# A change to a kernel

A Trainium2 kernel in Tile. Each change is traced through the code before it is run; then its result is given, and at the end why.

## The inputs

From the reference program:

~~~python
kernel_name = 'mk_decoder_preln_d2_seqx_r8_1fea44'
~~~

The reference program's inputs, by name, type and shape:

~~~text
x: float32 [4, 256, 256]
ctx_1024: float32 [4, 256, 128]
L0_attn_Wq: float32 [256, 256]
L0_attn_Wk: float32 [64, 256]
L0_attn_Wv: float32 [64, 256]
L0_attn_Wo: float32 [256, 256]
L0_xattn_in_proj_w: float32 [256, 128]
L0_xattn_conv_w: float32 [256, 1, 4]
L0_xattn_conv_b: float32 [256]
L0_xattn_x_proj_w: float32 [40, 256]
L0_xattn_dt_proj_w: float32 [256, 8]
L0_xattn_dt_proj_b: float32 [256]
L0_xattn_A_log: float32 [256, 16]
L0_xattn_D: float32 [256]
L0_ffn_gate_w: float32 [704, 256]
L0_ffn_up_w: float32 [704, 256]
L0_ffn_down_w: float32 [256, 704]
L0_ffn_gate_s: float32 [704]
L0_ffn_up_s: float32 [704]
L0_ffn_down_s: float32 [256]
L1_attn_w_qkv: float32 [3072, 256]
L1_attn_w_o: float32 [256, 2048]
L1_attn_qn_g: float32 [128]
L1_attn_qn_b: float32 [128]
L1_attn_kn_g: float32 [128]
L1_attn_kn_b: float32 [128]
L1_xattn_in_proj_w: float32 [256, 128]
L1_xattn_conv_w: float32 [256, 4]
L1_xattn_conv_b: float32 [256]
L1_xattn_x_proj_w: float32 [40, 256]
L1_xattn_dt_proj_w: float32 [256, 8]
L1_xattn_dt_proj_b: float32 [256]
L1_xattn_A_log: float32 [256, 16]
L1_xattn_D: float32 [256]
L1_ffn_Wr: float32 [32, 256]
L1_ffn_br: float32 [32]
L1_ffn_W1: float32 [32, 128, 256]
L1_ffn_W2: float32 [32, 256, 128]
L1_ffn_Ws1: float32 [256, 256]
L1_ffn_Ws2: float32 [256, 256]
~~~

## The kernel

This version passes the check below.

~~~python
import math
from contextlib import ExitStack
import concourse.bass as bass
import concourse.tile as tile
from concourse import mybir
from concourse.masks import make_identity
from concourse._compat import with_exitstack
F32 = mybir.dt.float32
AF = mybir.ActivationFunctionType
ALU = mybir.AluOpType
AX = mybir.AxisListType
P = 128
B, S, HID = 4, 256, 256
NT = B * S // P
TOK = B * S
M_CONVW, M_CONVB, M_DTB, M_D, M_ALOG, M_COLS = 0, 8, 10, 12, 14, 46
P_GATES, P_UPS, P_COLS = 2 * M_COLS, 2 * M_COLS + 6, 2 * M_COLS + 12
R_DOWNS, R_BR, R_QG, R_QB, R_KG, R_KB, R_COLS = 0, 256, 288, 416, 544, 672, 800
C_COS0, C_SIN0, C_MASK0, C_COS1, C_SIN1, C_MASK1, C_COLS = 0, 64, 128, 512, 768, 1024, 1408
INTER = 704
NIC = 6
NH1, NKV1, D1 = 16, 4, 128
NE, EM = 32, 128
NEG = -1.0e30
SOFTCAP = 30.0
E_LOW = math.exp(-SOFTCAP)
@with_exitstack
def decoder_kernel(
    ctx: ExitStack,
    tc: tile.TileContext,
    x_in: bass.AP,
    ctx_in: bass.AP,
    params: bass.AP,
    rows: bass.AP,
    consts: bass.AP,
    wqkv0_in: bass.AP,
    wo0_in: bass.AP,
    m0_inproj: bass.AP,
    m0_xproj: bass.AP,
    m0_dtproj: bass.AP,
    gate_in: bass.AP,
    up_in: bass.AP,
    down_in: bass.AP,
    wqkv1_in: bass.AP,
    wo1_in: bass.AP,
    m1_inproj: bass.AP,
    m1_xproj: bass.AP,
    m1_dtproj: bass.AP,
    wr_in: bass.AP,
    w1_in: bass.AP,
    w2_in: bass.AP,
    ws1_in: bass.AP,
    ws2_in: bass.AP,
    out: bass.AP,
):
    nc = tc.nc
    mm = nc.tensor.matmul
    cpool = ctx.enter_context(tc.tile_pool(name="cpool", bufs=1))
    small = ctx.enter_context(tc.tile_pool(name="small", bufs=4))
    work = ctx.enter_context(tc.tile_pool(name="work", bufs=2))
    psum = []
    def ps():
        return psum[-1].tile([P, 512], F32, tag="ps", name="ps")
    x = cpool.tile([P, NT, HID], F32, name="x")
    x_tok = x_in.rearrange("(t p) d -> p t d", p=P)
    cst = cpool.tile([P, C_COLS], F32, name="cst")
    par = cpool.tile([P, P_COLS], F32, name="par")
    row = cpool.tile([P, R_COLS], F32, name="row")
    ctxT = cpool.tile([P, TOK], F32, name="ctxT")
    wqkv1 = cpool.tile([P, 2, 3072], F32, name="wqkv1")
    mw = []
    for l in range(2):
        mw.append(
            (
                cpool.tile([P, 256], F32, name=f"inproj{l}"),
                cpool.tile([P, 2, 40], F32, name=f"xproj{l}"),
                cpool.tile([8, 256], F32, name=f"dtproj{l}"),
            )
        )
    y1 = cpool.tile([P, 2, TOK], F32, name="y1")
    ident = cpool.tile([P, P], F32, name="ident")
    make_identity(nc, ident)
    nhalf = cpool.tile([P, 24], F32, name="nhalf")
    nc.gpsimd.memset(nhalf, -0.5)
    dpool = ctx.enter_context(tc.tile_pool(name="dpool", bufs=1, space=bass.MemoryType.DRAM))
    for b in range(B):
        nc.sync.dma_start(out=x[:, 2 * b : 2 * b + 2, :], in_=x_tok[:, 2 * b : 2 * b + 2, :])
    nc.scalar.dma_start(out=cst, in_=consts)
    nc.scalar.dma_start(out=ctxT, in_=ctx_in)
    nc.scalar.dma_start(out=par, in_=params)
    for l, src in enumerate(((m0_inproj, m0_xproj, m0_dtproj), (m1_inproj, m1_xproj, m1_dtproj))):
        for dst, s in zip(mw[l], src):
            nc.scalar.dma_start(out=dst, in_=s)
    nc.scalar.dma_start(out=row, in_=rows.to_broadcast([P, R_COLS]))
    def ln_stats(srcs):
        n = len(srcs)
        mv = small.tile([P, n, 2], F32, tag="ln_mv", name="ln_mv")
        for i, s in enumerate(srcs):
            st = small.tile([P, 6], F32, tag="ln_st", name="ln_st")
            nc.vector.bn_stats(st, s)
            nc.vector.bn_aggr(mv[:, i, :], st)
        rs = small.tile([P, n], F32, tag="ln_rs", name="ln_rs")
        nc.vector.tensor_scalar(rs, mv[:, :, 1], 1e-5, None, ALU.add)
        nc.gpsimd.tensor_tensor(rs, rs, nhalf[:, 0:n], ALU.pow)
        return mv, rs
    def ln_transposed(b, dst):
        mv, rs = ln_stats([x[:, 2 * b + c, :] for c in range(2)])
        pt = ps()
        for c in range(2):
            xn = work.tile([P, HID], F32, tag="xn", name="xn")
            nc.vector.tensor_scalar(
                xn, x[:, 2 * b + c, :], mv[:, c, 0:1], rs[:, c : c + 1], ALU.subtract, ALU.mult
            )
            for f in range(2):
                nc.tensor.transpose(
                    pt[:, f * 256 + c * P : f * 256 + (c + 1) * P], xn[:, f * P : (f + 1) * P], ident
                )
        nc.scalar.copy(dst, pt.rearrange("p (f t) -> p f t", f=2))
    def mamba_core(l, fp, sp, psm, psy):
        def ps_m():
            return psm.tile([P, 512], F32, tag="psm", name="psm")
        inproj, xproj, dtproj = mw[l]
        o = l * M_COLS
        y = y_all[l]
        u = fp.tile([P, 2, TOK], F32, tag="u", name="u")
        dt = fp.tile([P, 2, TOK], F32, tag="dt", name="dt")
        du = fp.tile([P, 2, TOK], F32, tag="du", name="du")
        xdbl = fp.tile([40, TOK], F32, tag="xdbl", name="xdbl")
        negA = fp.tile([P, 32], F32, tag="negA", name="negA")
        bc = [dpool.tile([32, 512], F32, name=f"bc{l}{bp}") for bp in range(2)]
        for c in range(2):
            xp = fp.tile([P, B, S + 3], F32, tag="xp", name="xp")
            nc.gpsimd.memset(xp[:, :, 0:3], 0.0)
            for bp in range(2):
                pi = ps_m()
                mm(
                    pi,
                    lhsT=inproj[:, c * P : (c + 1) * P],
                    rhs=ctxT[:, bp * 512 : (bp + 1) * 512],
                    start=True,
                    stop=True,
                )
                nc.scalar.copy(
                    xp[:, 2 * bp : 2 * bp + 2, 3 : S + 3], pi.rearrange("p (b t) -> p b t", b=2)
                )
            cv = fp.tile([P, B, S], F32, tag="cv", name="cv")
            w = o + M_CONVW + 4 * c
            nc.vector.tensor_scalar(cv, xp[:, :, 0:S], par[:, w : w + 1], None, ALU.mult)
            for k in range(1, 4):
                nc.vector.scalar_tensor_tensor(
                    cv, xp[:, :, k : k + S], par[:, w + k : w + k + 1], cv, ALU.mult, ALU.add
                )
            nc.scalar.activation(
                u[:, c, :],
                cv.rearrange("p b t -> p (b t)"),
                AF.Silu,
                bias=par[:, o + M_CONVB + c : o + M_CONVB + c + 1],
            )
        for bp in range(2):
            cols = slice(bp * 512, (bp + 1) * 512)
            px = ps_m()
            for c in range(2):
                mm(px[0:40, :], lhsT=xproj[:, c, :], rhs=u[:, c, cols], start=(c == 0), stop=(c == 1))
            nc.scalar.copy(xdbl[:, cols], px[0:40, :])
            nc.sync.dma_start(out=bc[bp], in_=xdbl[8:40, cols])
        nc.scalar.preload_act_table_set("natural_log_exp_and_others")
        nc.scalar.activation(negA, par[:, o + M_ALOG : o + M_ALOG + 32], AF.Exp)
        nc.vector.tensor_scalar(negA, negA, -1.0, None, ALU.mult)
        for c in range(2):
            for bp in range(2):
                cols = slice(bp * 512, (bp + 1) * 512)
                bias = par[:, o + M_DTB + c : o + M_DTB + c + 1]
                pd = ps_m()
                mm(pd, lhsT=dtproj[:, c * P : (c + 1) * P], rhs=xdbl[0:8, cols], start=True, stop=True)
                e = fp.tile([P, 512], F32, tag="sp_e", name="sp_e")
                z = dt[:, c, cols]
                nc.vector.tensor_scalar(z, pd, bias, None, ALU.add)
                nc.vector.scalar_tensor_tensor(e, z, -1.0, z, ALU.mult, ALU.min)
                nc.vector.tensor_scalar(z, z, 0.0, None, ALU.max)
                nc.scalar.activation(e, e, AF.Exp)
                e1 = fp.tile([P, 512], F32, tag="sp_e1", name="sp_e1")
                nc.vector.tensor_scalar(e1, e, 1.0, None, ALU.add)
                lg = fp.tile([P, 512], F32, tag="sp_lg", name="sp_lg")
                nc.scalar.activation(lg, e1, AF.Ln)
                nc.vector.scalar_tensor_tensor(e, e1, 1.0, e, ALU.subtract, ALU.subtract)
                nc.vector.tensor_sub(lg, lg, e)
                nc.vector.tensor_add(z, z, lg)
                nc.vector.tensor_mul(du[:, c, cols], z, u[:, c, cols])
        for bp in range(2):
            cols = slice(bp * 512, (bp + 1) * 512)
            yps = [psy.tile([P, 512], F32, tag=f"y{c}", name=f"yps{c}") for c in range(2)]
            for ng in range(8):
                bt = sp.tile([P, 2, 512], F32, tag="bt", name="bt", bufs=3)
                ct = sp.tile([P, 2, 512], F32, tag="ct", name="ct", bufs=3)
                for dst, r in ((bt, 2 * ng), (ct, 16 + 2 * ng)):
                    nc.sync.dma_start(
                        out=dst,
                        in_=bc[bp][r : r + 2, :].unsqueeze(0).to_broadcast([P, 2, 512]),
                    )
                for c in range(2):
                    da = das[n_da[0] % 3]
                    n_da[0] += 1
                    dtv = dt[:, c, cols].rearrange("p (s t) -> p s t", s=2)
                    for i in range(2):
                        a = c * 16 + 2 * ng + i
                        nc.scalar.activation(
                            da[:, 2 * i : 2 * i + 2, 1:S],
                            dtv[:, :, 1:S],
                            AF.Exp,
                            scale=negA[:, a : a + 1],
                        )
                    h = sp.tile([P, 2, 512], F32, tag="h", name="h")
                    nc.vector.tensor_mul(
                        h, bt, du[:, c, cols].unsqueeze(1).to_broadcast([P, 2, 512])
                    )
                    hf = h.rearrange("p i t -> p (i t)")
                    nc.vector.tensor_tensor_scan(
                        hf, da.rearrange("p s t -> p (s t)"), hf, 0.0, ALU.mult, ALU.add
                    )
                    nc.vector.tensor_mul(h, h, ct)
                    for i in range(2):
                        mm(
                            yps[c],
                            lhsT=ident,
                            rhs=h[:, i, :],
                            start=(ng == 0 and i == 0),
                            stop=(ng == 7 and i == 1),
                        )
            for c in range(2):
                nc.vector.scalar_tensor_tensor(
                    y[:, c, cols],
                    u[:, c, cols],
                    par[:, o + M_D + c : o + M_D + c + 1],
                    yps[c],
                    ALU.mult,
                    ALU.add,
                )
    def mamba_gate(l, b):
        mv, rs = ln_stats([x[:, 2 * b + c, :] for c in range(2)])
        nb = small.tile([P, 2], F32, tag="g_nb", name="g_nb")
        nc.vector.scalar_tensor_tensor(nb, mv[:, :, 0], -1.0, rs, ALU.mult, ALU.mult)
        pt = ps()
        for c in range(2):
            sz = work.tile([P, S], F32, tag="sz", name="sz")
            nc.scalar.activation(
                sz, x[:, 2 * b + c, :], AF.Silu, bias=nb[:, c : c + 1], scale=rs[:, c : c + 1]
            )
            yg = work.tile([P, S], F32, tag="yg", name="yg")
            nc.gpsimd.tensor_mul(yg, y_all[l][:, c, b * S : (b + 1) * S], sz)
            for lh in range(2):
                nc.tensor.transpose(
                    pt[:, lh * 256 + c * P : lh * 256 + (c + 1) * P],
                    yg[:, lh * P : (lh + 1) * P],
                    ident,
                )
        xb = x[:, 2 * b : 2 * b + 2, :]
        nc.vector.tensor_add(xb, xb, pt.rearrange("p (t d) -> p t d", t=2))
    stage_a = ctx.enter_context(ExitStack())
    front = stage_a.enter_context(tc.tile_pool(name="front", bufs=1))
    scan = stage_a.enter_context(tc.tile_pool(name="scan", bufs=2))
    psum_a = [
        stage_a.enter_context(tc.tile_pool(name=n, bufs=k, space=bass.MemoryType.PSUM))
        for n, k in (("psp", 4), ("psm", 2), ("psy", 1))
    ]
    psum.append(psum_a[0])
    das = [front.tile([P, 4, S], F32, name=f"da{i}") for i in range(3)]
    for d_ in das:
        nc.gpsimd.memset(d_[:, :, 0:1], 0.0)
    n_da = [0]
    y_all = [front.tile([P, 2, TOK], F32, name="y0"), y1]
    with ExitStack() as ph:
        wp = ph.enter_context(tc.tile_pool(name="a0w", bufs=1))
        ap = ph.enter_context(tc.tile_pool(name="a0", bufs=1))
        wqkv0 = wp.tile([P, 2, 384], F32, name="wqkv0")
        nc.sync.dma_start(out=wqkv0, in_=wqkv0_in)
        wo0 = wp.tile([P, 2, HID], F32, name="wo0")
        nc.sync.dma_start(out=wo0, in_=wo0_in)
        ones = wp.tile([P, 32], F32, name="ones")
        nc.gpsimd.memset(ones, 1.0)
        e_low = wp.tile([P, P], F32, name="e_low")
        nc.gpsimd.memset(e_low, E_LOW)
        mask0 = cst[:, C_MASK0 : C_MASK0 + 384]
        for b in range(B):
            xnT = work.tile([P, 2, S], F32, tag="xnT", name="xnT")
            ln_transposed(b, xnT)
            r = ap.tile([P, 2, 12, 32], F32, tag="r", name="r")
            rr = ap.tile([P, 2, 10, 32], F32, tag="rr", name="rr")
            for c in range(2):
                pq = ps()
                for f in range(2):
                    mm(
                        pq[:, 0:384],
                        lhsT=xnT[:, f, c * P : (c + 1) * P],
                        rhs=wqkv0[:, f, :],
                        start=(f == 0),
                        stop=(f == 1),
                    )
                cos = cst[:, C_COS0 + 32 * c : C_COS0 + 32 * c + 32]
                sin = cst[:, C_SIN0 + 32 * c : C_SIN0 + 32 * c + 32]
                q3 = pq[:, 0:320].rearrange("p (h d) -> p h d", d=32)
                nc.vector.tensor_mul(r[:, c, 0:10, :], q3, cos.unsqueeze(1).to_broadcast([P, 10, 32]))
                for half in range(2):
                    lo, hi = half * 16, (1 - half) * 16
                    nc.vector.tensor_mul(
                        rr[:, c, :, lo : lo + 16],
                        q3[:, :, hi : hi + 16],
                        sin[:, lo : lo + 16].unsqueeze(1).to_broadcast([P, 10, 16]),
                    )
                nc.scalar.copy(
                    r[:, c, 10:12, :], pq[:, 320:384].rearrange("p (h d) -> p h d", d=32)
                )
            nc.gpsimd.tensor_add(r[:, :, 0:10, :], r[:, :, 0:10, :], rr)
            rf = r.rearrange("p c h d -> p (c h) d")
            mean = small.tile([P, 24], F32, tag="a0_mean", name="a0_mean")
            nc.vector.tensor_reduce(mean, rf, AX.X, ALU.add)
            nc.vector.tensor_scalar(mean, mean, 1.0 / 32, None, ALU.mult)
            nc.vector.tensor_sub(rf, rf, mean.unsqueeze(2).to_broadcast([P, 24, 32]))
            sq = ap.tile([P, 24, 32], F32, tag="sq", name="sq")
            nc.gpsimd.tensor_mul(sq, rf, rf)
            rs = small.tile([P, 2, 12], F32, tag="a0_rs", name="a0_rs")
            rs24 = rs.rearrange("p c h -> p (c h)")
            nc.vector.tensor_reduce(rs24, sq, AX.X, ALU.add)
            nc.vector.tensor_scalar(rs24, rs24, 1.0 / 32, 1e-6, ALU.mult, ALU.add)
            nc.gpsimd.tensor_tensor(rs24, rs24, nhalf, ALU.pow)
            qn = ap.tile([P, 2, 8, 32], F32, tag="qn", name="qn")
            krep = ap.tile([P, 2, 2, 4, 32], F32, tag="krep", name="krep")
            vn = ap.tile([P, 2, 2, 32], F32, tag="vn", name="vn")
            nc.vector.tensor_mul(
                qn, r[:, :, 0:8, :], rs[:, :, 0:8].unsqueeze(3).to_broadcast([P, 2, 8, 32])
            )
            nc.vector.tensor_mul(
                vn, r[:, :, 10:12, :], rs[:, :, 10:12].unsqueeze(3).to_broadcast([P, 2, 2, 32])
            )
            qkT = ap.tile([P, 4, S], F32, tag="qkT", name="qkT")
            for c in range(2):
                nc.gpsimd.tensor_mul(
                    krep[:, c],
                    r[:, c, 8:10, :].unsqueeze(2).to_broadcast([P, 2, 4, 32]),
                    rs[:, c, 8:10].unsqueeze(2).unsqueeze(3).to_broadcast([P, 2, 4, 32]),
                )
                pt = ps()
                for g in range(2):
                    nc.tensor.transpose(
                        pt[:, g * P : (g + 1) * P],
                        qn[:, c, 4 * g : 4 * g + 4, :].rearrange("p h d -> p (h d)"),
                        ident,
                    )
                    nc.tensor.transpose(
                        pt[:, (2 + g) * P : (3 + g) * P],
                        krep[:, c, g].rearrange("p h d -> p (h d)"),
                        ident,
                    )
                nc.scalar.copy(
                    qkT[:, :, c * P : (c + 1) * P], pt.rearrange("p (k t) -> p k t", k=4)
                )
            attnT = ap.tile([P, 2, S], F32, tag="attnT", name="attnT")
            for g in range(2):
                pr = ap.tile([P, 4, 384], F32, tag="pr", name="pr", bufs=2)
                for j in range(4):
                    hp = slice(32 * j, 32 * j + 32)
                    psc = ps()
                    mm(psc[:, 0:256], lhsT=qkT[hp, 2 + g, 0:P], rhs=qkT[hp, g, :], start=True, stop=True)
                    mm(
                        psc[:, 256:384],
                        lhsT=qkT[hp, 2 + g, P:256],
                        rhs=qkT[hp, g, P:256],
                        start=True,
                        stop=True,
                    )
                    nc.scalar.activation(
                        pr[:, j, :], psc[:, 0:384], AF.Tanh, scale=256.0 / (math.sqrt(32.0) * SOFTCAP)
                    )
                nc.vector.tensor_tensor(
                    pr, pr, mask0.unsqueeze(1).to_broadcast([P, 4, 384]), ALU.min
                )
                nc.scalar.activation(pr, pr, AF.Exp, scale=SOFTCAP)
                po, pden = ps(), ps()
                for j in range(4):
                    hp = slice(32 * j, 32 * j + 32)
                    for dst, l0, l1 in ((po, vn[:, 0, g, :], vn[:, 1, g, :]), (pden, ones, ones)):
                        mm(dst[hp, 0:256], lhsT=l0, rhs=pr[:, j, 0:256], start=True, stop=False)
                        mm(dst[hp, 0:P], lhsT=l1, rhs=e_low, start=False, stop=False)
                        mm(dst[hp, P:256], lhsT=l1, rhs=pr[:, j, 256:384], start=False, stop=True)
                rden = ap.tile([P, S], F32, tag="rden", name="rden")
                nc.vector.reciprocal(rden, pden[:, 0:256])
                nc.vector.tensor_mul(attnT[:, g, :], po[:, 0:256], rden)
            pout = ps()
            for c in range(2):
                for g in range(2):
                    mm(
                        pout[:, c * 256 : (c + 1) * 256],
                        lhsT=attnT[:, g, c * P : (c + 1) * P],
                        rhs=wo0[:, g, :],
                        start=(g == 0),
                        stop=(g == 1),
                    )
            xb = x[:, 2 * b : 2 * b + 2, :]
            nc.vector.tensor_add(xb, xb, pout.rearrange("p (t d) -> p t d", t=2))
    mamba_core(0, front, scan, *psum_a[1:])
    nc.sync.dma_start(out=wqkv1, in_=wqkv1_in)
    wh = wqkv1[:, :, 0 : 20 * D1].rearrange("p f (h d) -> p f h d", d=D1)
    wmean = cpool.tile([P, 2, 20], F32, name="wmean")
    nc.vector.tensor_reduce(wmean, wh, AX.X, ALU.add)
    nc.vector.tensor_scalar(wmean, wmean, 1.0 / D1, None, ALU.mult)
    for f in range(2):
        nc.gpsimd.tensor_sub(wh[:, f], wh[:, f], wmean[:, f, :].unsqueeze(2).to_broadcast([P, 20, D1]))
    with ExitStack() as ph:
        wp = ph.enter_context(tc.tile_pool(name="f0w", bufs=1))
        fp = ph.enter_context(tc.tile_pool(name="f0", bufs=2))
        gw = wp.tile([P, 2, INTER], F32, name="gw")
        nc.sync.dma_start(out=gw, in_=gate_in)
        uw = wp.tile([P, 2, INTER], F32, name="uw")
        nc.sync.dma_start(out=uw, in_=up_in)
        dw = wp.tile([P, NIC, HID], F32, name="dw")
        nc.sync.dma_start(out=dw, in_=down_in)
        for hf in range(2):
            xnT = wp.tile([P, 2, 512], F32, tag="f_xnT", name="f_xnT")
            for bb in range(2):
                mamba_gate(0, 2 * hf + bb)
                ln_transposed(2 * hf + bb, xnT[:, :, bb * S : (bb + 1) * S])
            hT = wp.tile([P, NIC, 512], F32, tag="hT", name="hT")
            for ic in range(NIC):
                m = min(P, INTER - ic * P)
                pg, pu = ps(), ps()
                for dst, w in ((pg, gw), (pu, uw)):
                    for f in range(2):
                        mm(
                            dst[0:m, :],
                            lhsT=w[:, f, ic * P : ic * P + m],
                            rhs=xnT[:, f, :],
                            start=(f == 0),
                            stop=(f == 1),
                        )
                sg = fp.tile([P, 512], F32, tag="sg", name="sg")
                nc.scalar.activation(
                    sg[0:m, :], pg[0:m, :], AF.Silu, scale=par[0:m, P_GATES + ic : P_GATES + ic + 1]
                )
                nc.vector.scalar_tensor_tensor(
                    hT[0:m, ic, :],
                    pu[0:m, :],
                    par[0:m, P_UPS + ic : P_UPS + ic + 1],
                    sg[0:m, :],
                    ALU.mult,
                    ALU.mult,
                )
            for t in range(4):
                pd = ps()
                for ic in range(NIC):
                    m = min(P, INTER - ic * P)
                    mm(
                        pd[:, 0:HID],
                        lhsT=hT[0:m, ic, t * P : (t + 1) * P],
                        rhs=dw[0:m, ic, :],
                        start=(ic == 0),
                        stop=(ic == NIC - 1),
                    )
                dn = fp.tile([P, HID], F32, tag="dn", name="dn")
                nc.vector.tensor_mul(dn, pd[:, 0:HID], row[:, R_DOWNS : R_DOWNS + HID])
                nc.gpsimd.tensor_add(x[:, 4 * hf + t, :], x[:, 4 * hf + t, :], dn)
    mamba_core(1, front, scan, *psum_a[1:])
    psum.pop()
    stage_a.close()
    ew = ctx.enter_context(tc.tile_pool(name="ew", bufs=2))
    with ExitStack() as ph:
        wp = ph.enter_context(tc.tile_pool(name="a1w", bufs=1))
        ap = ph.enter_context(tc.tile_pool(name="a1", bufs=2))
        ps_q, ps_s, ps_p, ps_o = [
            ph.enter_context(tc.tile_pool(name=n, bufs=2, space=bass.MemoryType.PSUM))
            for n in ("ps_q", "ps_s", "ps_p", "ps_o")
        ]
        psum.append(ps_o)
        wo1 = wp.tile([P, NH1, HID], F32, name="wo1")
        nc.sync.dma_start(out=wo1, in_=wo1_in)
        tabs = []
        for gcol, bcol in ((R_QG, R_QB), (R_KG, R_KB)):
            g_ = row[:, gcol : gcol + D1]
            b_ = row[:, bcol : bcol + D1]
            cg = wp.tile([P, 2, D1], F32, name=f"cg{gcol}")
            sg = wp.tile([P, 2, D1], F32, name=f"sg{gcol}")
            bt = wp.tile([P, 2, D1], F32, name=f"bt{gcol}")
            bs = wp.tile([P, 2, D1], F32, name=f"bs{gcol}")
            cos = cst[:, C_COS1 : C_COS1 + 256].rearrange("p (c d) -> p c d", c=2)
            sin = cst[:, C_SIN1 : C_SIN1 + 256].rearrange("p (c d) -> p c d", c=2)
            nc.gpsimd.tensor_mul(cg, cos, g_.unsqueeze(1).to_broadcast([P, 2, D1]))
            nc.gpsimd.tensor_mul(bt, cos, b_.unsqueeze(1).to_broadcast([P, 2, D1]))
            for lo, hi in ((0, 64), (64, 0)):
                for dst, v in ((sg, g_), (bs, b_)):
                    nc.gpsimd.tensor_mul(
                        dst[:, :, lo : lo + 64],
                        sin[:, :, lo : lo + 64],
                        v[:, hi : hi + 64].unsqueeze(1).to_broadcast([P, 2, 64]),
                    )
            nc.gpsimd.tensor_add(bt, bt, bs)
            tabs.append((cg, sg, bt))
        mask1 = cst[:, C_MASK1 : C_MASK1 + 384]
        qks = 1.0 / math.sqrt(D1)
        btT = wp.tile([P, S], F32, name="btT")
        ptb = ps_p.tile([P, 512], F32, tag="pp", name="pt")
        for c in range(2):
            nc.tensor.transpose(ptb[:, c * P : (c + 1) * P], tabs[0][2][:, c, :], ident)
        nc.vector.tensor_scalar(btT, ptb[:, 0:S], qks, None, ALU.mult)
        nc.scalar.preload_act_table_set("natural_log_exp_and_others")
        def rsqrt(ss, scale):
            v, l_, r0, t_, r_ = [
                small.tile([P, 2, 4], F32, tag=f"rq{i}", name=f"rq{i}") for i in range(5)
            ]
            nc.vector.tensor_scalar(v, ss, 1.0 / D1, 1e-5, ALU.mult, ALU.add)
            nc.scalar.activation(l_, v, AF.Ln)
            nc.scalar.activation(r0, l_, AF.Exp, scale=-0.5)
            nc.vector.tensor_mul(t_, v, r0)
            nc.vector.scalar_tensor_tensor(t_, t_, -0.5 * scale, r0, ALU.mult, ALU.mult)
            nc.vector.scalar_tensor_tensor(r_, t_, 1.5 * scale, r0, ALU.add, ALU.mult)
            return r_
        def project(xnT, c, ch):
            pq = ps_q.tile([P, 512], F32, tag="pq", name="pq")
            for f in range(2):
                mm(
                    pq,
                    lhsT=xnT[:, f, c * P : (c + 1) * P],
                    rhs=wqkv1[:, f, ch * 512 : (ch + 1) * 512],
                    start=(f == 0),
                    stop=(f == 1),
                )
            return pq
        def rotate(xnT, c, ch, ss):
            cg, sg, _ = tabs[ch == 4]
            pq = project(xnT, c, ch)
            sq = ap.tile([P, 512], F32, tag="sq", name="sq")
            nc.scalar.activation(sq, pq, AF.Square)
            qr = ap.tile([P, 4, D1], F32, tag="qr", name="qr", bufs=3)
            qs = ap.tile([P, 4, D1], F32, tag="qs", name="qs")
            nc.vector.tensor_mul(
                qr,
                pq.rearrange("p (h d) -> p h d", h=4),
                cg[:, c, :].unsqueeze(1).to_broadcast([P, 4, D1]),
            )
            nc.vector.tensor_mul(
                qs.rearrange("p h (two d) -> p h two d", two=2),
                pq.rearrange("p (h two d) -> p h two d", h=4, two=2)[:, :, ::-1, :],
                sg[:, c, :].rearrange("p (two d) -> p two d", two=2).unsqueeze(1).to_broadcast([P, 4, 2, 64]),
            )
            nc.vector.tensor_reduce(ss, sq.rearrange("p (h d) -> p h d", h=4), AX.X, ALU.add)
            nc.vector.tensor_add(qr, qr, qs)
            return qr
        def transposed(qr, c, dst):
            pt = ps_p.tile([P, 512], F32, tag="pp", name="pt")
            for i in range(4):
                nc.tensor.transpose(pt[:, i * P : (i + 1) * P], qr[:, i, :], ident)
            nc.scalar.copy(dst[:, :, c * P : (c + 1) * P], pt.rearrange("p (h t) -> p h t", h=4))
        def queries(xnT, g, qT):
            ss = small.tile([P, 2, 4], F32, tag="qss", name="qss")
            for c in range(2):
                transposed(rotate(xnT, c, g, ss[:, c, :]), c, qT)
            return rsqrt(ss, qks)
        def keys_values(b):
            xnT = work.tile([P, 2, S], F32, tag="xnT", name="xnT")
            ln_transposed(b, xnT)
            kT = ap.tile([P, NKV1, S], F32, tag="kT", name="kT")
            ss = small.tile([P, 2, 4], F32, tag="qss", name="qss")
            krs = [rotate(xnT, c, 4, ss[:, c, :]) for c in range(2)]
            rk = rsqrt(ss, 1.0)
            vt = ap.tile([P, 2, NKV1 * D1], F32, tag="vt", name="vt")
            for c in range(2):
                nc.scalar.copy(vt[:, c, :], project(xnT, c, 5))
            for c in range(2):
                for i in range(4):
                    nc.vector.scalar_tensor_tensor(
                        krs[c][:, i, :], krs[c][:, i, :], rk[:, c, i : i + 1], tabs[1][2][:, c, :],
                        ALU.mult, ALU.add,
                    )
                transposed(krs[c], c, kT)
            e = ap.tile([P, NKV1, 384], F32, tag="e", name="e")
            pe = ps()
            mm(pe, lhsT=btT[:, 0:P], rhs=kT[:, :, 0:P], start=True, stop=True)
            nc.vector.tensor_add(
                e[:, :, 0:P],
                pe.rearrange("p (g k) -> p g k", g=4),
                mask1[:, 0:P].unsqueeze(1).to_broadcast([P, 4, P]),
            )
            for gp in range(2):
                pe = ps()
                mm(pe, lhsT=btT[:, P:256], rhs=kT[:, 2 * gp : 2 * gp + 2, :], start=True, stop=True)
                nc.vector.tensor_add(
                    e[:, 2 * gp : 2 * gp + 2, P:384],
                    pe.rearrange("p (g k) -> p g k", g=2),
                    mask1[:, P:384].unsqueeze(1).to_broadcast([P, 2, 256]),
                )
            return xnT, kT, vt, e
        def scores(qT, rq, kT, e):
            sc = ap.tile([P, 4, 384], F32, tag="sc", name="sc")
            p0 = ps_s.tile([P, 512], F32, tag="psc", name="p0")
            for j in range(4):
                mm(p0[:, j * P : (j + 1) * P], lhsT=qT[:, j, 0:P], rhs=kT[:, 0:P], start=True, stop=True)
            for j in range(4):
                nc.vector.scalar_tensor_tensor(
                    sc[:, j, 0:P], p0[:, j * P : (j + 1) * P], rq[:, 0, j : j + 1], e[:, 0:P],
                    ALU.mult, ALU.add,
                )
            for jp in range(2):
                p1 = ps_s.tile([P, 512], F32, tag="psc", name="p1")
                for j in range(2):
                    mm(
                        p1[:, j * 256 : (j + 1) * 256],
                        lhsT=qT[:, 2 * jp + j, P:256],
                        rhs=kT,
                        start=True,
                        stop=True,
                    )
                for j in range(2):
                    h = 2 * jp + j
                    nc.vector.scalar_tensor_tensor(
                        sc[:, h, P:384], p1[:, j * 256 : (j + 1) * 256], rq[:, 1, h : h + 1], e[:, P:384],
                        ALU.mult, ALU.add,
                    )
            nm = small.tile([P, 2, 4], F32, tag="nm", name="nm")
            nc.vector.tensor_reduce(nm[:, 0, :], sc[:, :, 0:P], AX.X, ALU.max, negate=True)
            nc.vector.tensor_reduce(nm[:, 1, :], sc[:, :, P:384], AX.X, ALU.max, negate=True)
            rsum = small.tile([P, 2, 4], F32, tag="rsum", name="rsum")
            for j in range(4):
                for qc, part in ((0, sc[:, j, 0:P]), (1, sc[:, j, P:384])):
                    nc.scalar.activation(
                        part, part, AF.Exp, bias=nm[:, qc, j : j + 1], accum_out=rsum[:, qc, j : j + 1]
                    )
            nc.vector.reciprocal(rsum, rsum)
            for qc, part, w in ((0, sc[:, :, 0:P], P), (1, sc[:, :, P:384], 256)):
                nc.gpsimd.tensor_mul(part, part, rsum[:, qc, :].unsqueeze(2).to_broadcast([P, 4, w]))
            return sc
        def weighted(sc, vt, g, oT):
            vcols = slice(g * D1, (g + 1) * D1)
            pTb = ap.tile([P, 4, P], F32, tag="pTb", name="pTb")
            pt = ps_p.tile([P, 512], F32, tag="pp", name="pt")
            for j in range(4):
                nc.tensor.transpose(pt[:, j * P : (j + 1) * P], sc[:, j, 256:384], ident)
            nc.scalar.copy(pTb.rearrange("p j q -> p (j q)"), pt)
            for jp in range(2):
                pTa = ap.tile([P, 2, 2, P], F32, tag="pTa", name="pTa", bufs=3)
                pt = ps_p.tile([P, 512], F32, tag="pp", name="pt")
                for j in range(2):
                    for qc in range(2):
                        k = 2 * j + qc
                        nc.tensor.transpose(
                            pt[:, k * P : (k + 1) * P], sc[:, 2 * jp + j, qc * P : (qc + 1) * P], ident
                        )
                nc.scalar.copy(pTa.rearrange("p j c q -> p (j c q)"), pt)
                po = ps()
                mm(po, lhsT=vt[:, 0, vcols], rhs=pTa.rearrange("p j c q -> p (j c q)"), start=True, stop=False)
                mm(
                    po.rearrange("p (j c q) -> p j c q", j=2, c=2)[:, :, 1, :],
                    lhsT=vt[:, 1, vcols],
                    rhs=pTb[:, 2 * jp : 2 * jp + 2, :],
                    start=False,
                    stop=True,
                )
                nc.scalar.copy(oT[:, 2 * jp : 2 * jp + 2, :], po.rearrange("p (j q) -> p j q", j=2))
        def project_out(b, oTs):
            pout = ps()
            for c in range(2):
                for h in range(NH1):
                    mm(
                        pout[:, c * 256 : (c + 1) * 256],
                        lhsT=oTs[h // 4][:, h % 4, c * P : (c + 1) * P],
                        rhs=wo1[:, h, :],
                        start=(h == 0),
                        stop=(h == NH1 - 1),
                    )
            xb = x[:, 2 * b : 2 * b + 2, :]
            nc.vector.tensor_add(xb, xb, pout.rearrange("p (t d) -> p t d", t=2))
            mamba_gate(1, b)
            nc.scalar.preload_act_table_set("natural_log_exp_and_others")
        queued, scored, oTs = [], [], []
        def finish():
            b, g, sc, vt = scored.pop(0)
            oTs.append(ap.tile([P, 4, S], F32, tag="oT", name="oT", bufs=5))
            weighted(sc, vt, g, oTs[-1])
            if g == NKV1 - 1:
                project_out(b, oTs)
                oTs.clear()
        def score():
            b, g, qT, rq, kT, vt, e = queued.pop(0)
            scored.append((b, g, scores(qT, rq, kT[:, g, :], e[:, g, :]), vt))
        for b in range(B):
            xnT, kT, vt, e = keys_values(b)
            for g in range(NKV1):
                qT = ap.tile([P, 4, S], F32, tag="qT", name="qT", bufs=3)
                rq = queries(xnT, g, qT)
                queued.append((b, g, qT, rq, kT, vt, e))
                if len(queued) > 1:
                    score()
                if len(scored) > 1:
                    finish()
        score()
        while scored:
            finish()
        psum.pop()
    with ExitStack() as ph:
        wp = ph.enter_context(tc.tile_pool(name="moew", bufs=1))
        tp = ph.enter_context(tc.tile_pool(name="moet", bufs=4))
        ps_h = ph.enter_context(tc.tile_pool(name="ps_h", bufs=3, space=bass.MemoryType.PSUM))
        ps_e = ph.enter_context(tc.tile_pool(name="ps_e", bufs=5, space=bass.MemoryType.PSUM))
        psum.append(ps_e)
        EG = 4
        def expert_weights(eg):
            w1 = ew.tile([P, EG, 2, EM], F32, tag="w1", name="w1")
            nc.sync.dma_start(out=w1, in_=w1_in[:, eg * EG : (eg + 1) * EG])
            w2 = ew.tile([P, EG, HID], F32, tag="w2", name="w2")
            nc.sync.dma_start(out=w2, in_=w2_in[:, eg * EG : (eg + 1) * EG])
            return w1, w2
        wr = wp.tile([P, 2, NE], F32, name="wr")
        nc.sync.dma_start(out=wr, in_=wr_in)
        ws1 = wp.tile([P, 2, 2, EM], F32, name="ws1")
        nc.sync.dma_start(out=ws1, in_=ws1_in)
        ws2 = wp.tile([P, 2, HID], F32, name="ws2")
        nc.sync.dma_start(out=ws2, in_=ws2_in)
        xnT = wp.tile([P, 2, TOK], F32, name="moe_xnT")
        acc = wp.tile([P, NT, HID], F32, name="acc")
        gate = wp.tile([P, NT, NE], F32, name="gate")
        sig = wp.tile([P, NT, NE], F32, name="sig")
        for b in range(B):
            ln_transposed(b, xnT[:, :, b * S : (b + 1) * S])
        pr = ps()
        for t in range(NT):
            for f in range(2):
                mm(
                    pr[:, t * NE : (t + 1) * NE],
                    lhsT=xnT[:, f, t * P : (t + 1) * P],
                    rhs=wr[:, f, :],
                    start=(f == 0),
                    stop=(f == 1),
                )
        nc.vector.tensor_add(
            sig,
            pr[:, 0 : NT * NE].rearrange("p (t e) -> p t e", t=NT),
            row[:, R_BR : R_BR + NE].unsqueeze(1).to_broadcast([P, NT, NE]),
        )
        nc.scalar.activation(sig, sig, AF.Sigmoid)
        s4 = sig.rearrange("p t (g k) -> p (t g) k", k=4)
        pair = [s4[:, :, k] for k in range(4)]
        hi = wp.tile([P, 3, NT * 8], F32, name="hi")
        lo = wp.tile([P, 3, NT * 8], F32, name="lo")
        for k in range(2):
            nc.vector.tensor_tensor(hi[:, k, :], pair[2 * k], pair[2 * k + 1], ALU.max)
            nc.vector.tensor_tensor(lo[:, k, :], pair[2 * k], pair[2 * k + 1], ALU.min)
        nc.vector.tensor_tensor(hi[:, 2, :], hi[:, 0, :], hi[:, 1, :], ALU.max)
        nc.vector.tensor_tensor(lo[:, 2, :], hi[:, 0, :], hi[:, 1, :], ALU.min)
        nc.vector.tensor_tensor(lo[:, 0, :], lo[:, 0, :], lo[:, 1, :], ALU.max)
        nc.vector.tensor_tensor(lo[:, 2, :], lo[:, 2, :], lo[:, 0, :], ALU.max)
        gsel = wp.tile([P, NT, 12], F32, name="gsel")
        nc.vector.memset(gsel, 8.0)
        nc.vector.tensor_add(
            gsel[:, :, 0:8],
            hi[:, 2, :].rearrange("p (t g) -> p t g", t=NT),
            lo[:, 2, :].rearrange("p (t g) -> p t g", t=NT),
        )
        esel = wp.tile([P, NT, NE + 2], F32, name="esel")
        nc.vector.memset(esel, 8.0)
        top = wp.tile([P, NT, 8], F32, name="top")
        gm = wp.tile([P, NT, 12], F32, name="gm")
        for t in range(NT):
            nc.vector.max(top[:, t, :], gsel[:, t, :])
            nc.vector.match_replace(gm[:, t, :], top[:, t, :], gsel[:, t, :], -8.0)
        nc.vector.tensor_scalar(gm, gm, -8.0, None, ALU.is_equal)
        for t in range(NT):
            nc.vector.tensor_mul(
                esel[:, t, 0:NE].rearrange("p (g k) -> p g k", k=4),
                sig[:, t, :].rearrange("p (g k) -> p g k", k=4),
                gm[:, t, 0:8].unsqueeze(2).to_broadcast([P, 8, 4]),
            )
        etop = wp.tile([P, NT, 8], F32, name="etop")
        em = wp.tile([P, NT, NE + 2], F32, name="em")
        for t in range(NT):
            nc.vector.max(etop[:, t, :], esel[:, t, :])
            nc.vector.match_replace(em[:, t, :], etop[:, t, :], esel[:, t, :], -8.0)
        nc.vector.scalar_tensor_tensor(
            gate, em[:, :, 0:NE], -8.0, sig, ALU.is_equal, ALU.mult
        )
        gs = wp.tile([P, NT], F32, name="gs")
        nc.vector.tensor_reduce(gs, gate, AX.X, ALU.add)
        nc.vector.tensor_scalar(gs, gs, 1e-20, None, ALU.add)
        nc.vector.reciprocal(gs, gs)
        nc.vector.tensor_mul(gate, gate, gs.unsqueeze(2).to_broadcast([P, NT, NE]))
        nc.vector.tensor_scalar(gate, gate, 2.5, None, ALU.mult)
        def hidden(w1, hf):
            ph_ = ps_h.tile([P, 512], F32, tag="ph", name="ph")
            for f in range(2):
                mm(
                    ph_,
                    lhsT=w1[:, f, :],
                    rhs=xnT[:, f, hf * 512 : (hf + 1) * 512],
                    start=(f == 0),
                    stop=(f == 1),
                )
            hr = tp.tile([P, 512], F32, tag="hr", name="hr")
            nc.scalar.activation(hr, ph_, AF.Relu)
            hT = tp.tile([P, 512], F32, tag="hT1", name="hT1")
            nc.gpsimd.tensor_mul(hT, hr, hr)
            return hT
        for hf in range(2):
            hs = [hidden(ws1[:, j], hf) for j in range(2)]
            for t2 in range(2):
                po = ps()
                for t in range(2):
                    for j in range(2):
                        mm(
                            po[:, t * 256 : (t + 1) * 256],
                            lhsT=hs[j][:, (2 * t2 + t) * P : (2 * t2 + t + 1) * P],
                            rhs=ws2[:, j, :],
                            start=(j == 0),
                            stop=(j == 1),
                        )
                nc.scalar.copy(
                    acc[:, 4 * hf + 2 * t2 : 4 * hf + 2 * t2 + 2, :],
                    po.rearrange("p (t d) -> p t d", t=2),
                )
        def experts_out(e, w2, hf, hT):
            for t2 in range(2):
                po = ps()
                for t in range(2):
                    tl = 2 * t2 + t
                    mm(
                        po[:, t * 256 : (t + 1) * 256],
                        lhsT=hT[:, tl * P : (tl + 1) * P],
                        rhs=w2,
                        start=True,
                        stop=True,
                    )
                for t in range(2):
                    tl = 4 * hf + 2 * t2 + t
                    nc.vector.scalar_tensor_tensor(
                        acc[:, tl, :],
                        po[:, t * 256 : (t + 1) * 256],
                        gate[:, tl, e : e + 1],
                        acc[:, tl, :],
                        ALU.mult,
                        ALU.add,
                    )
        waiting = []
        for eg in range(NE // EG):
            w1, w2 = expert_weights(eg)
            for i in range(EG):
                for hf in range(2):
                    waiting.append((eg * EG + i, w2[:, i, :], hf, hidden(w1[:, i], hf)))
                    if len(waiting) > 2:
                        experts_out(*waiting.pop(0))
        for step in waiting:
            experts_out(*step)
        out_tok = out.rearrange("(t p) d -> p t d", p=P)
        for b in range(B):
            tl = slice(2 * b, 2 * b + 2)
            nc.gpsimd.tensor_add(acc[:, tl, :], acc[:, tl, :], x[:, tl, :])
            nc.sync.dma_start(out=out_tok[:, tl, :], in_=acc[:, tl, :])
def _constants():
    import numpy as np
    f32 = np.float32
    c = np.zeros((P, C_COLS), f32)
    pos = np.arange(S, dtype=f32)
    for dim, c_cos, c_sin in ((32, C_COS0, C_SIN0), (D1, C_COS1, C_SIN1)):
        inv = f32(1.0) / f32(1000000.0) ** (np.arange(0, dim, 2, dtype=f32) / f32(dim))
        fr = (pos[:, None] * inv[None, :].astype(f32)).astype(f32)
        cos, sin = np.cos(fr), np.sin(fr)
        cos = np.concatenate([cos, cos], 1).reshape(2, P, dim).transpose(1, 0, 2).reshape(P, 2 * dim)
        sin = np.concatenate([-sin, sin], 1).reshape(2, P, dim).transpose(1, 0, 2).reshape(P, 2 * dim)
        c[:, c_cos : c_cos + 2 * dim] = cos
        c[:, c_sin : c_sin + 2 * dim] = sin
    i = np.arange(256)[None, :]
    j = np.arange(P)[:, None]
    win = np.where((j <= i) & (j > i - 64), 1.0, -1.0)
    c[:, C_MASK0 : C_MASK0 + 256] = win
    c[:, C_MASK0 + 256 : C_MASK0 + 384] = win[:, 0:P]
    causal = np.where(np.arange(P)[None, :] > np.arange(P)[:, None], NEG, 0.0)
    c[:, C_MASK1 : C_MASK1 + P] = causal
    c[:, C_MASK1 + 256 : C_MASK1 + 384] = causal
    return c
def kernel(**inputs):
    import numpy as np
    import concourse.bacc as bacc
    from concourse.bass_utils import run_bass_kernel_spmd
    a = {k: np.asarray(v) for k, v in inputs.items()}
    f32 = np.float32
    def chunks(w):
        k, n = w.shape
        return w.reshape(k // P, P, n).transpose(1, 0, 2)
    def percol(v):
        return chunks(v.reshape(v.shape[0], -1)).reshape(P, -1)
    def pad768(v):
        o = np.zeros((NIC * P,) + v.shape[1:], f32)
        o[: v.shape[0]] = v
        return o
    cols = []
    for l in range(2):
        p = f"L{l}_xattn_"
        cols += [
            percol(a[p + "conv_w"].reshape(256, 4)),
            percol(a[p + "conv_b"]),
            percol(a[p + "dt_proj_b"]),
            percol(a[p + "D"]),
            percol(a[p + "A_log"]),
        ]
    cols += [percol(pad768(a["L0_ffn_gate_s"])), percol(pad768(a["L0_ffn_up_s"]))]
    rows = [
        a["L0_ffn_down_s"],
        a["L1_ffn_br"],
        a["L1_attn_qn_g"],
        a["L1_attn_qn_b"],
        a["L1_attn_kn_g"],
        a["L1_attn_kn_b"],
    ]
    arrays = {
        "x": a["x"].reshape(TOK, HID),
        "ctxT": a["ctx_1024"].reshape(TOK, P).T,
        "params": np.concatenate(cols, 1),
        "rows": np.concatenate(rows)[None, :],
        "consts": _constants(),
        "wqkv0": chunks(
            np.concatenate([a["L0_attn_Wq"], a["L0_attn_Wk"], a["L0_attn_Wv"]], 0).T
        ),
        "wo0": chunks(a["L0_attn_Wo"].T),
        "m0_inproj": a["L0_xattn_in_proj_w"].T,
        "m0_xproj": chunks(a["L0_xattn_x_proj_w"].T),
        "m0_dtproj": a["L0_xattn_dt_proj_w"].T,
        "gate": chunks(a["L0_ffn_gate_w"].T),
        "up": chunks(a["L0_ffn_up_w"].T),
        "down": chunks(pad768(a["L0_ffn_down_w"].T)),
        "wqkv1": chunks(a["L1_attn_w_qkv"].T),
        "wo1": chunks(a["L1_attn_w_o"].T),
        "m1_inproj": a["L1_xattn_in_proj_w"].T,
        "m1_xproj": chunks(a["L1_xattn_x_proj_w"].T),
        "m1_dtproj": a["L1_xattn_dt_proj_w"].T,
        "wr": chunks(a["L1_ffn_Wr"].T),
        "w1": a["L1_ffn_W1"].reshape(NE, EM, 2, P).transpose(3, 0, 2, 1),
        "w2": a["L1_ffn_W2"].transpose(2, 0, 1),
        "ws1": a["L1_ffn_Ws1"].reshape(2, EM, 2, P).transpose(3, 0, 2, 1),
        "ws2": chunks(a["L1_ffn_Ws2"].T),
    }
    arrays = {f"in_{k}_dram": np.ascontiguousarray(v) for k, v in arrays.items()}
    nc = bacc.Bacc("TRN2", target_bir_lowering=False, num_devices=1)
    args = [
        nc.dram_tensor(n, v.shape, mybir.dt.from_np(v.dtype), kind="ExternalInput").ap()
        for n, v in arrays.items()
    ]
    args.append(nc.dram_tensor("out_dram", (TOK, HID), F32, kind="ExternalOutput").ap())
    with tile.TileContext(nc) as tc:
        decoder_kernel(tc, *args)
    r = run_bass_kernel_spmd(nc, [arrays], core_ids=[0])
    return r.results[0]["out_dram"].reshape(B, S, HID)
~~~

## The check

Each version is built for the chip and then run in the instruction-level simulator with its race detector on. The run must end, and the outputs must be finite and agree with the reference within bounds. A version can fail by a data race, a semaphore race, a deadlock, NaN or inf, wrong values, a read of memory that it has not written, or a refusal by the build. The simulator fills memory that was never written with NaN and refuses most reads of bytes that still belong to an earlier tile. Tile gives a tile its slot at its first write; tiles of one tag take their slots in the order in which the code first writes them, while other ready work may be reordered; a deadlock over slots is found when the kernel is built. The race detector takes semaphore waits and drains, with what follows from them, as order. Queue order serves between TensorE's matmuls and transposes, except in the row-tile case below; on another engine it does not order a compute instruction's write after an earlier compute instruction's read, whatever the distance. It also counts as data races, when nothing orders them, two engines on one PSUM bank and 32-partition quadrant, reads included; two matmuls from different row tiles of one tiling mode into one bank and quadrant; and two Pool instructions in which different Q7 cores both read or both write the same 16 partitions, the cores being counted from each operand's start partition. A wait on an engine's compute instruction covers its earlier compute instructions. Most reads of SBUF or PSUM bytes last written under another tensor's name are refused, padding included.

## Change 1, to the kernel above

~~~diff
--- before.py
+++ after.py
@@ -116,7 +116,7 @@
                     pt[:, f * 256 + c * P : f * 256 + (c + 1) * P], xn[:, f * P : (f + 1) * P], ident
                 )
         nc.scalar.copy(dst, pt.rearrange("p (f t) -> p f t", f=2))
-    def mamba_core(l, fp, sp, psm, psy):
+    def mamba_core(l, fp, sp, psm, psd):
         def ps_m():
             return psm.tile([P, 512], F32, tag="psm", name="psm")
         inproj, xproj, dtproj = mw[l]
@@ -163,78 +163,51 @@
                 mm(px[0:40, :], lhsT=xproj[:, c, :], rhs=u[:, c, cols], start=(c == 0), stop=(c == 1))
             nc.scalar.copy(xdbl[:, cols], px[0:40, :])
             nc.sync.dma_start(out=bc[bp], in_=xdbl[8:40, cols])
-        nc.scalar.preload_act_table_set("natural_log_exp_and_others")
         nc.scalar.activation(negA, par[:, o + M_ALOG : o + M_ALOG + 32], AF.Exp)
-        nc.vector.tensor_scalar(negA, negA, -1.0, None, ALU.mult)
-        for c in range(2):
-            for bp in range(2):
+        nc.vector.tensor_scalar(negA, negA, 1e-25, -1.0, ALU.max, ALU.mult)
+        parts = []
+        for bp in range(2):
+            for c in range(2):
                 cols = slice(bp * 512, (bp + 1) * 512)
                 bias = par[:, o + M_DTB + c : o + M_DTB + c + 1]
                 pd = ps_m()
                 mm(pd, lhsT=dtproj[:, c * P : (c + 1) * P], rhs=xdbl[0:8, cols], start=True, stop=True)
-                e = fp.tile([P, 512], F32, tag="sp_e", name="sp_e")
-                z = dt[:, c, cols]
-                nc.vector.tensor_scalar(z, pd, bias, None, ALU.add)
-                nc.vector.scalar_tensor_tensor(e, z, -1.0, z, ALU.mult, ALU.min)
-                nc.vector.tensor_scalar(z, z, 0.0, None, ALU.max)
-                nc.scalar.activation(e, e, AF.Exp)
-                e1 = fp.tile([P, 512], F32, tag="sp_e1", name="sp_e1")
+                e = fp.tile([P, 512], F32, tag=f"sp_e{bp}{c}", name="sp_e")
+                e1 = fp.tile([P, 512], F32, tag=f"sp_e1{bp}{c}", name="sp_e1")
+                nc.scalar.activation(e, pd, AF.Abs, bias=bias)
+                nc.scalar.activation(dt[:, c, cols], pd, AF.Relu, bias=bias)
+                nc.scalar.activation(e, e, AF.Exp, scale=-1.0)
                 nc.vector.tensor_scalar(e1, e, 1.0, None, ALU.add)
-                lg = fp.tile([P, 512], F32, tag="sp_lg", name="sp_lg")
-                nc.scalar.activation(lg, e1, AF.Ln)
-                nc.vector.scalar_tensor_tensor(e, e1, 1.0, e, ALU.subtract, ALU.subtract)
-                nc.vector.tensor_sub(lg, lg, e)
-                nc.vector.tensor_add(z, z, lg)
-                nc.vector.tensor_mul(du[:, c, cols], z, u[:, c, cols])
+                parts.append((c, cols, e, e1))
+        for c, cols, e, e1 in parts:
+            z = dt[:, c, cols]
+            nc.vector.scalar_tensor_tensor(e, e1, 1.0, e, ALU.subtract, ALU.subtract)
+            nc.vector.tensor_sub(z, z, e)
+            nc.scalar.activation(e1, e1, AF.Ln)
+            nc.vector.tensor_add(z, z, e1)
+            nc.vector.tensor_mul(du[:, c, cols], z, u[:, c, cols])
+            nc.gpsimd.memset(z.rearrange("p (s t) -> p s t", s=2)[:, :, 0:1], 1e28)
         for bp in range(2):
             cols = slice(bp * 512, (bp + 1) * 512)
-            yps = [psy.tile([P, 512], F32, tag=f"y{c}", name=f"yps{c}") for c in range(2)]
-            for ng in range(8):
-                bt = sp.tile([P, 2, 512], F32, tag="bt", name="bt", bufs=3)
-                ct = sp.tile([P, 2, 512], F32, tag="ct", name="ct", bufs=3)
-                for dst, r in ((bt, 2 * ng), (ct, 16 + 2 * ng)):
-                    nc.sync.dma_start(
-                        out=dst,
-                        in_=bc[bp][r : r + 2, :].unsqueeze(0).to_broadcast([P, 2, 512]),
-                    )
+            for c in range(2):
+                nc.scalar.activation(
+                    y[:, c, cols], u[:, c, cols], AF.Copy, scale=par[:, o + M_D + c : o + M_D + c + 1]
+                )
+            for n in range(16):
+                bt = sp.tile([P, 512], F32, tag="bt", name="bt", bufs=4)
+                ct = sp.tile([P, 512], F32, tag="ct", name="ct", bufs=4)
+                for dst, r in ((bt, n), (ct, 16 + n)):
+                    nc.sync.dma_start(out=dst, in_=bc[bp][r : r + 1, :].to_broadcast([P, 512]))
                 for c in range(2):
-                    da = das[n_da[0] % 3]
-                    n_da[0] += 1
-                    dtv = dt[:, c, cols].rearrange("p (s t) -> p s t", s=2)
-                    for i in range(2):
-                        a = c * 16 + 2 * ng + i
-                        nc.scalar.activation(
-                            da[:, 2 * i : 2 * i + 2, 1:S],
-                            dtv[:, :, 1:S],
-                            AF.Exp,
-                            scale=negA[:, a : a + 1],
-                        )
-                    h = sp.tile([P, 2, 512], F32, tag="h", name="h")
-                    nc.vector.tensor_mul(
-                        h, bt, du[:, c, cols].unsqueeze(1).to_broadcast([P, 2, 512])
-                    )
-                    hf = h.rearrange("p i t -> p (i t)")
-                    nc.vector.tensor_tensor_scan(
-                        hf, da.rearrange("p s t -> p (s t)"), hf, 0.0, ALU.mult, ALU.add
-                    )
-                    nc.vector.tensor_mul(h, h, ct)
-                    for i in range(2):
-                        mm(
-                            yps[c],
-                            lhsT=ident,
-                            rhs=h[:, i, :],
-                            start=(ng == 0 and i == 0),
-                            stop=(ng == 7 and i == 1),
-                        )
-            for c in range(2):
-                nc.vector.scalar_tensor_tensor(
-                    y[:, c, cols],
-                    u[:, c, cols],
-                    par[:, o + M_D + c : o + M_D + c + 1],
-                    yps[c],
-                    ALU.mult,
-                    ALU.add,
-                )
+                    a = c * 16 + n
+                    h = psd.tile([P, 512], F32, tag="h", name="h")
+                    nc.scalar.activation(h, dt[:, c, cols], AF.Exp, scale=negA[:, a : a + 1])
+                    db = sp.tile([P, 512], F32, tag="db", name="db", bufs=4)
+                    nc.gpsimd.tensor_mul(db, bt, du[:, c, cols])
+                    nc.vector.tensor_tensor_scan(h, h, db, 0.0, ALU.mult, ALU.add)
+                    hc = sp.tile([P, 512], F32, tag="hc", name="hc", bufs=4)
+                    nc.vector.tensor_mul(hc, h, ct)
+                    nc.gpsimd.tensor_add(y[:, c, cols], y[:, c, cols], hc)
     def mamba_gate(l, b):
         mv, rs = ln_stats([x[:, 2 * b + c, :] for c in range(2)])
         nb = small.tile([P, 2], F32, tag="g_nb", name="g_nb")
@@ -260,13 +233,9 @@
     scan = stage_a.enter_context(tc.tile_pool(name="scan", bufs=2))
     psum_a = [
         stage_a.enter_context(tc.tile_pool(name=n, bufs=k, space=bass.MemoryType.PSUM))
-        for n, k in (("psp", 4), ("psm", 2), ("psy", 1))
+        for n, k in (("psp", 4), ("psm", 1), ("psd", 3))
     ]
     psum.append(psum_a[0])
-    das = [front.tile([P, 4, S], F32, name=f"da{i}") for i in range(3)]
-    for d_ in das:
-        nc.gpsimd.memset(d_[:, :, 0:1], 0.0)
-    n_da = [0]
     y_all = [front.tile([P, 2, TOK], F32, name="y0"), y1]
     with ExitStack() as ph:
         wp = ph.enter_context(tc.tile_pool(name="a0w", bufs=1))
~~~

### Trace

1. Hunks, in order.
- The signature `psd` replaces `psy`.
- The preload before `negA` goes; `negA` gets a floor of 1e-25 and the sign in one instruction.
- The softplus becomes two loops, with tags `sp_e{bp}{c}` and `sp_e1{bp}{c}` in `front`; `sp_lg` goes; `pd` is read by ScalarE twice; a Pool memset puts 1e28 in `dt`.
- The scan loop: `y` is seeded with D·u by a Copy activation; 16 trips of `bt`/`ct` [P,512] at bufs 4; `h` in PSUM pool `psd`; `db` and `hc` in SBUF; Pool accumulates into `y`. The matmuls into `yps` go.
- The pools become psp 4, psm 1, psd 3; `das` and `n_da` go.

2. PSUM count. Each tile [P,512] fp32 takes 2048 bytes, one bank. `psp` has one tag at 4, `psm` one tag at 1, `psd` one tag `h` at 3: 4+1+3 = 8 banks, the number there are. The call `mamba_core(0, front, scan, *psum_a[1:])` passes psm and psd in the right places. It fits.

3. SBUF. In `scan`, before: bt 3·4 KiB, ct 3·4, h 2·4 = 32 KiB. After: four tags of 4·2 KiB = 32 KiB. In `front`, three tags of 2 KiB and three `da` of 4 KiB, 18 KiB in all, give way to eight tags of 2 KiB, 16 KiB. The total shrinks by 2 KiB. Could tags collide? The e tags are sp_e00, sp_e01, sp_e10, sp_e11; the e1 tags are sp_e100, sp_e101, sp_e110, sp_e111. All eight are distinct.

4. Does one `psm` slot deadlock? `pi` is written by one matmul and read by `nc.scalar.copy`; `px` by two matmuls and a copy; `pd` by one matmul and the Abs and Relu activations. No instruction needs two psm tiles at once, and none waits for a later tile of the tag before its release. The slot passes along in code order.

5. Are e and e1 kept alive for the second loop? `parts` holds four pairs, each with its own tag at bufs 1 (pool default). For (0,0) the first loop writes sp_e00 and sp_e100, and the second reads them. Layer 1 takes the slots again after layer 0's last readers, with no tile of layer 0 waiting on layer 1. No cycle.

6. Softplus arithmetic, with v = pd + bias. e = Abs(v), then Exp with scale -1.0 gives exp(-|v|). dt = Relu(v) = max(v,0). e1 = 1+e. Then e = (e1-1)-e, the rounding residue; z = z-e; e1 = Ln(e1); z = z+e1. The old code formed max(v,0) + (Ln(e1) - residue). It is the same sum in another order. `nc.scalar.activation(e1, e1, AF.Ln)` overwrites e1 after the residue read it; the two are on different engines, and the write-after-read goes through Tile's dependency tracking. Relu and abs appear in every set according to the Trainium skill's ScalarE page, and loads are placed before activations that need them, so the missing preload changes time only.

7. Does the 1e28 memset reach `du`? `tensor_mul(du[:, c, cols], z, u...)` precedes the memset in code, and both touch z, so the Pool write waits for the VectorE read. The view z [P,512] as (s=2, t=256), slice 0:1, hits columns 0 and 256: the first tokens of the two batches. For bp=1, cols 512..1023, the hits are 512 and 768. Every one of the four batches is covered for both c. Nothing later needs the true dt there, since `dt` is read only by the decay Exp. The view splits a contiguous slice, so it is an access pattern on the same tile and no copy.

8. The decay at those columns. negA = -max(exp(A_log), 1e-25), so dt·negA is at most -1e3, and exp gives 0. Could the product overflow to inf? That needs exp(A_log) above 3.4e10; the input draw is not printed, but A_log of state-space form is small. Even -inf gives 0 by the exp special result. At t=256 the state becomes 0·h + db, the wanted reset; at t=0 the initial is 0.0. The floor matters only where exp(A_log) is below 1e-25, where decay at the other columns is 1 either way.

9. The negA instruction: (in max 1e-25) mult -1.0, in place, both fp32 immediates, correct sign. Readers `negA[:, a : a + 1]` with a = c·16 + n: 0, 16 first; 7, 23 for n=7; 15, 31 last. All 32 are used once per bp.

10. DMA rows. bt takes row n (0..15) and ct 16+n (16..31) of bc [32,512], which hold xdbl 8..39: B then C. `bc[bp][r : r + 1, :].to_broadcast([P, 512])` broadcasts a [1,512] pattern, the source repeating, which the Trainium skill's DMA page allows. The last row is 31, inside.

11. Operand legality in the scan. `activation(h, ...)` writes fp32 to PSUM: a 4-byte dtype, allowed. `tensor_tensor_scan(h, h, db, ...)` has one PSUM input and one SBUF input, where the Trainium skill's PSUM page permits at most one. Output over data0 is element for element at the same address, each a[t] being read before its result is written; no shift exists, and with two tensors no split-port mode applies. `tensor_mul(hc, h, ct)` again has one PSUM input. The Pool instructions touch bt, du, db, y, hc and dt, all SBUF; none touches h.

12. Banks and races on h. Trip n=0: c=0 takes slot 0, c=1 slot 1; n=1: c=0 slot 2, c=1 slot 0 again after hc's multiply released it. Each slot is a whole bank, so ScalarE writing one while VectorE works in another never shares a bank. Within a slot: ScalarE write, VectorE scan, VectorE multiply, each a tracked dependency.

13. y. `activation(y[:, c, cols], u[:, c, cols], AF.Copy, scale=par[...])` writes D·u before the 16 Pool adds; the adds read and write the same range, tracked RAW. Is a [P,1] scale with Copy legal? The ScalarE page takes scale as a per-partition pointer and a plain copy on that engine; Copy has special operand handling, but the bias is left at its default and not a pointer. The builder's code is not printed, which leaves a small doubt. All Pool operands start at partition 0, so core k keeps to its own partitions throughout and no cross-core overlap occurs. After n=15, y = D·u + ΣC·h, as before. For l=0 that is `y0`, for l=1 `y1`, and `mamba_gate` reads both after.

14. Slots of db, hc, bt, ct at bufs 4. bt(n) is released after two Pool multiplies, ct(n) after two VectorE multiplies. bt(4) waits for bt(0)'s readers, which depend on du and nothing later. db waits on scans, scans on ScalarE's h, h on a release by an earlier multiply. Every edge points back in code order. No cycle.

15. Leftovers: `das`, `n_da` and `yps` have no remaining reader; `ident` still has transposes. No name dangles.

16. Weighing: no fault was followed to an end. The riskiest new access is the 1e28 written into `dt`, closed by the `du` multiply standing before the memset and by the floor `1e-25`. Next come the in-place PSUM scan, closed by its single PSUM input, and the pointer scale with Copy. Rounding differs, in summation order among other things, with a remote chance of flipping an expert choice. The forecast is that the version passes.

Verdict before the run: it passes the check (chance of passing: 86 in 100).

### Result

The version passed the check. It also gave the right result on a Trainium2 chip.

## Why change 1 passed

A near version produced NaN or inf:

~~~text
NonfiniteError: dt.float32@dt_817_set:[[2048, 128], [1, 512]]_scaled_and_biased has 256 nonfinite elements, 0.390625%
~~~

From that version to this one:

~~~diff
--- before.py
+++ after.py
@@ -165,5 +165,5 @@
             nc.sync.dma_start(out=bc[bp], in_=xdbl[8:40, cols])
         nc.scalar.activation(negA, par[:, o + M_ALOG : o + M_ALOG + 32], AF.Exp)
-        nc.vector.tensor_scalar(negA, negA, 1e-28, -1.0, ALU.max, ALU.mult)
+        nc.vector.tensor_scalar(negA, negA, 1e-25, -1.0, ALU.max, ALU.mult)
         parts = []
         for bp in range(2):
@@ -187,5 +187,5 @@
             nc.vector.tensor_add(z, z, e1)
             nc.vector.tensor_mul(du[:, c, cols], z, u[:, c, cols])
-            nc.gpsimd.memset(z.rearrange("p (s t) -> p s t", s=2)[:, :, 0:1], 1e32)
+            nc.gpsimd.memset(z.rearrange("p (s t) -> p s t", s=2)[:, :, 0:1], 1e28)
         for bp in range(2):
             cols = slice(bp * 512, (bp + 1) * 512)
~~~

The riskiest place is the reset value written into `dt`. `nc.scalar.activation(h, dt[:, c, cols], AF.Exp, scale=negA[:, a : a + 1])` first forms `dt * negA`, and that product must be large enough for Exp to give 0 yet stay within fp32.

The near version wrote 1e32. Its message counts 256 nonfinite elements, 0.390625% of 128·512 = 65536: two columns on all 128 partitions, exactly what `[:, :, 0:1]` with `s=2` selects. The name `..._scaled_and_biased` puts the inf before the Exp, so the simulator refuses it even though the ScalarE page gives −Inf → 0 for exp. Overflow of 3.4e38 at 1e32 needs |negA| above about 3.4e6, an `A_log` above about 15. The inputs are not printed, but the message implies such values.

With 1e28 the limit rises to 3.4e10, an `A_log` above about 24, and this run stayed under it. The floor moved along with it: 1e-25·1e28 = 1e3, so the decay at tokens 0 and 256 is still exp(−1000) = 0 for the smallest |negA|, and the scan restarts there.

The deciding rule, that the scaled input must be finite, comes from the message. `du` is safe because its multiply precedes the memset in the code.

The trace in hindsight. The forecast was right. Step 8 decided it: it put the overflow limit at 3.4e10, which is correct for 1e28. Two of its supports do not hold. "A_log of state-space form is small" was a guess about unprinted inputs; the near run's overflow at 1e32 needs |negA| above 3.4e6. "Even -inf gives 0 by the exp special result" matches the ScalarE page but does not save the version: the simulator stops on the nonfinite scaled value before Exp. Step 16 credits the `du` multiply and the floor, and leaves out the upper limit. The counts recompute: 8 banks, 32 KiB before and after in `scan`, 18 KiB to 16 KiB in `front`. The run settles step 13's doubt about a `[P,1]` scale with Copy.

To carry over. When a large sentinel is written into an activation's input to force Exp to 0, multiply it by both the smallest and the largest scale. The first product must still underflow Exp and the second must stay finite in fp32, because the simulator refuses an inf even where Exp would map it to 0.
